# A change to a kernel

A Trainium2 kernel in raw Bass. Each change is traced through the code before it is run; then its result is given, and at the end why.

## The inputs

From the reference program:

~~~python
kernel_name = 'mk_lm_tower_d1_tok_ids1024_r4_ae53a8'
~~~

The reference program's inputs, by name, type and shape:

~~~text
x: int32 [16, 128]
mask_BS_i1_0: int32 [16, 128]
L0_tok_emb: float32 [28, 256]
L0_tok_pca_lookup: float32 [28, 20]
L0_tok_proj_w: float32 [20, 256]
L0_tok_proj_b: float32 [256]
L0_tok_fus_w: float32 [512, 256]
L0_tok_fus_b: float32 [256]
L0_tok_ln_g: float32 [256]
L0_tok_ln_b: float32 [256]
L0_attn_Wq: float32 [256, 256]
L0_attn_Wv: float32 [256, 256]
L0_attn_q_norm_w: float32 [16, 16]
L0_attn_v_norm_w: float32 [16, 16]
L0_ffn_w1: float32 [1024, 256]
L0_ffn_conv_w: float32 [1024, 1, 3]
L0_ffn_conv_b: float32 [1024]
L0_ffn_w2: float32 [256, 1024]
~~~

## The kernel

This version passes the check below. Parts that the changes do not touch are left out, as marked.

~~~python
import concourse.bass as bass
from concourse import mybir
from contextlib import ExitStack
F32 = mybir.dt.float32
F16 = mybir.dt.float16
I32 = mybir.dt.int32
I8 = mybir.dt.int8
ALU = mybir.AluOpType
ACT = mybir.ActivationFunctionType
AX = mybir.AxisListType
B, T, D = 16, 128, 256
V, PCA = 28, 20
NH, DH = 16, 16
HID = 1024
U = 2
NP = B // U
KC = D // 128
NJ = HID // 128
C = T // 2
NG = 4
EPS = 1e-5
RMS_EPS = 1e-8
# ... lines 23 to 25 left out
def lm_tower_kernel(nc, ids, mask, embT, pcaT, projwT, projb, fusw, fusb, ln_g, ln_b,
                    wqT, wvT, qw, vw, w1T, convw, convb, w2T, out):
    ctx = ExitStack()
    with ctx:
        def sb(name, shape, dt=F32):
            return ctx.enter_context(nc.sbuf_tensor(name, shape, dt))
        def pb(name):
            return ctx.enter_context(nc.psum_tensor(name, [128, 512], F32))
        def sem(name):
            return ctx.enter_context(nc.semaphore(name))
# ... lines 36 to 42 stand in the diff
        feat = sb("feat", [64, B * T])
        embT_s = sb("embT_s", [128, KC, V])
# ... lines 45 to 51 stand in the diff
        table = sb("table", [64, 2 * D])
# ... lines 53 to 55 left out
        vw_b = sb("vw_b", [128, D])
        qw_s = sb("qw_s", [128, KC])
        wq_s = sb("wq_s", [128, KC, D])
        wv_s = sb("wv_s", [128, KC, D])
        w1_s = sb("w1_s", [128, KC * HID])
        w2_s = sb("w2_s", [128, NJ * D])
# ... lines 62 to 67 left out
        cw_s = sb("cw_s", [128, NJ, 3])
        cw_x = sb("cw_x", [128, NJ, 3])
        cb_s = sb("cb_s", [128, NJ])
        ident = sb("ident", [128, 128])
        ident16 = sb("ident16", [128, 128], F16)
# ... lines 73 to 75 left out
        heads = sb("heads", [128, 8])
        parity = sb("parity", [128, 2])
# ... lines 78 to 84 stand in the diff
        ssf = sb("ssf", [128, U])
        var0 = sb("var0", [128, U])
        rstd0 = sb("rstd0", [128, U])
        bst = sb("bst", [128, U, 6])
        mv1 = sb("mv1", [128, U, 2])
        var1 = sb("var1", [128, U])
        rstd1 = sb("rstd1", [128, U])
        shift1 = sb("shift1", [128, U])
        X = sb("X", [128, U, D])
        XT = sb("XT", [128, KC, U, T])
        KM = sb("KM", [128, KC * U * 2, 2, C])
        QT = sb("QT", [128, KC, U, T])
# ... lines 97 to 113 stand in the diff
        var2 = sb("var2", [128, U])
# ... lines 115 to 123 left out
        xsT = sb("xsT", [128, 2 * U * KC * 128], F16)
# ... lines 125 to 138 left out
        PA = [pb("PA0"), pb("PA1")]
        PS = [pb("PS0"), pb("PS1")]
        PO = pb("PO")
        HB = [pb("PH0"), pb("PH1")]
        PY = pb("PY")
        def hidps(j):
            return HB[j % 2][:, 0:U * T]
        def stream(g, u):
            return h[:, bass.ds(g * (U * D) + u * D, D)]
# ... lines 148 to 150 left out
        ld_ids, ld_tab, ld_tab2, ld_att, ld_w1, ld_w2, ld_small = (sem(n) for n in (
# ... lines 152 to 178 stand in the diff
            "h_ps", "tap1_ok", "tap0_ok", "conv_ok", "silu_ok"))
        mx_c, mx_ok, mt_ps = sem("mx_c"), sem("mx_ok"), sem("mt_ps")
        b_c = sem("b_c")
        rb_ps, rb_ok, hs_ok, hq_ok, y_ps, y_ok, out_done = (sem(n) for n in (
            "rb_ps", "rb_ok", "hs_ok", "hq_ok", "y_ps", "y_ok", "out_done"))
        def wait(eng, s, value):
            if not (isinstance(value, int) and value <= 0):
                eng.wait_ge(s, value)
        def pipeline(eng, step):
            def pair(n):
# ... lines 189 to 195 left out
        def first(g):
            return 0 if isinstance(g, int) and g == 0 else None
        def on(stage, g, *part):
            if g is not None:
                stage(g, *part)
# ... lines 201 to 231 stand in the diff
                wait(sp, s_ps, 4 * g)
                sp.sem_inc(sp_seen, 1)
                wait(sp, qt_ok, g + 1)
                sp.sem_inc(sp_seen, 1)
                if isinstance(g, int) and g == 0:
                    wait(sp, vd_zero, 2)
# ... lines 238 to 250 left out
            def store(g):
                wait(sp, y_ok, g + 1)
                sp.dma_start(out[bass.ds(g * U, U), :, :].rearrange("b t d -> t b d"),
# ... lines 254 to 259 stand in the diff
            pipeline(sp, step)
            sp.wait_ge(out_done, 16 * NP)
        @block.gpsimd
        def _(pool):
            nc.gpsimd.iota(rowi[:, :], pattern=[[0, 1]], base=0, channel_multiplier=1).then_inc(pool_c, 1)
            nc.gpsimd.memset(tri128[:, :], 1.0).then_inc(pool_c, 1)
            nc.gpsimd.memset(ident[:, :], 1.0).then_inc(pool_c, 1)
            nc.gpsimd.memset(heads[:, :], 1.0).then_inc(pool_c, 1)
# ... lines 268 to 281 stand in the diff
            nc.gpsimd.memset(VD[:, :, :, :], 0.0).then_inc(vd_zero, 1)
# ... lines 283 to 312 stand in the diff
                    wait(pool, rb_ok, g + 1)
# ... lines 314 to 318 left out
            def add_tap(g, c):
                wait(pool, conv_ok, 8 * g + 2 * c + 2)
                part = hid[:, 2 * c:2 * c + 2, :, 1:T]
                nc.gpsimd.tensor_tensor(part, part, tap[:, c % 2, :, :, 0:T - 1], ALU.add).then_inc(tap0_ok, 1)
            def step(a, b, c, d):
# ... lines 324 to 327 left out
                on(quantise, d, 2)
# ... lines 329 to 357 stand in the diff
            def normalise(g):
                wait(act, shift1_ok, g + 1)
                wait(act, state_ps, g)
                for u in range(U):
                    ins = nc.scalar.activation(X[:, u, :], stream(g, u), ACT.Identity,
# ... lines 363 to 368 stand in the diff
                    ins = nc.scalar.activation(KM[:, :, r, :], PA[0][:, :].rearrange("p (n m) -> p n m", m=C),
                                               ACT.Copy, scale=parity[:, r:r + 1])
# ... lines 371 to 377 stand in the diff
                if isinstance(g, int) and g == 0:
                    wait(act, ld_att, 64)
                wait(act, qt_ps, g + 1)
                wait(act, qp_ok, 64 * g)
# ... lines 382 to 399 stand in the diff
                nc.scalar.activation(xs[:, 0, u, :], xq8[:, u, :], ACT.Copy, scale=adeq[:, u:u + 1]
                                     ).then_inc(xs_hi, 1)
# ... lines 402 to 408 stand in the diff
                wait(act, h_ps, 8 * g + j + 1)
                wait(act, hs_ok, 4 * g + j // 2 - 3)
                nc.scalar.activation(hid[:, j, :, :].rearrange("p u t -> p (u t)"), hidps(j), ACT.Identity,
                                     bias=cb_s[:, j:j + 1], scale=cw_x[:, j, 1:2])
# ... lines 413 to 467 left out
                on(take_xs, b)
# ... lines 469 to 484 stand in the diff
                             start=True, stop=True).then_inc(tab_ps, 1)
# ... lines 486 to 494 stand in the diff
            def transpose_x(g):
                wait(pe, x_ok, g + 1)
                for k in range(KC):
                    for u in range(U):
# ... lines 499 to 529 stand in the diff
                bank = PS[k]
# ... lines 531 to 537 stand in the diff
                        bank[:, b * 256:(b + 1) * 256],
                        KM[:, (k * U + u) * 2 + b, :, :].rearrange("p r m -> p (r m)"),
                        QP[:, k * U + u, :, b * C:(b + 1) * C],
                        start=True, stop=True)
# ... lines 542 to 548 stand in the diff
                        v = Vn[0:C, u, :].rearrange("p (r g e) -> p g r e", r=2, g=2 * NG)
                        ins = nc.tensor.matmul(PO[:, at:at + 128], X[0:C, u, k * 128:(k + 1) * 128],
                                               v[:, NG * k:NG * k + NG, :, :], start=True, stop=True)
                ins.then_inc(state_ps, 1)
            def attend(g, u, k):
                wait(pe, st_ok, 4 * g + 2 * u + k + 1)
# ... lines 555 to 558 left out
                for b in range(2):
# ... lines 560 to 562 left out
                    for r in range(NG):
                        hp = NG * k + r
                        v = VD[:, u, b, :].rearrange("p (r n) -> p r n", r=2)[:, :, hp * DH:(hp + 1) * DH]
                        ins = nc.tensor.matmul(
                            PO[b * C:(b + 1) * C, to + 32 * r:to + 32 * r + 32],
                            ST[k][:, (b * NG + r) * C:(b * NG + r + 1) * C], v,
                            start=(b == 0), stop=(b == 0 or r == NG - 1), skip_group_check=True)
# ... lines 570 to 579 stand in the diff
                            ins = nc.tensor.transpose(dst[:, h, u, k, :], xs[:, h, u, k * 128:(k + 1) * 128],
                                                      ident16[:, :])
                ins.then_inc(xst_ps, 1)
            def hidden(g, j):
# ... lines 584 to 588 left out
                for n, (h, k) in enumerate((h, k) for k in range(KC) for h in range(2)):
                    ins = nc.tensor.matmul(hidps(j), w1q[:, k, j * 128:(j + 1) * 128], xsT_v[:, h, :, k, :],
# ... lines 591 to 617 left out
            def step(a, b, c, d):
# ... lines 619 to 632 left out
                on(hidden, c, 3)
# ... lines 634 to 641 stand in the diff
                on(hidden, c, 7)
                on(weight_sums, first(a))
                on(turn_max, c)
                on(transpose_xs, b)
# ... lines 646 to 719 stand in the diff
                                        wmean[:, 0:1], 1.0 / XS, ALU.mult, ALU.mult).then_inc(w_ok, 1)
            def embed(g):
                wait(dve, rstd0_ok, g + 1)
                for u in range(U):
                    nc.vector.scalar_tensor_tensor(out=stream(g, u), in0=PA[u][:, D:2 * D], scalar=rstd0[:, u:u + 1],
                                                   in1=lnb_b[:, :], op0=ALU.mult, op1=ALU.add).then_inc(h1_ok, 1)
            def moments1(g):
                wait(dve, h1_ok, 2 * g + 2)
# ... lines 728 to 734 stand in the diff
                    nc.vector.bn_aggr(mv1[:, u, :], bst[:, u, :]).then_inc(mv1_ok, 1)
            def shift(g):
                wait(dve, rstd1_ok, g + 1)
                wait(dve, x_ok, g)
                nc.vector.scalar_tensor_tensor(out=shift1[:, :], in0=mv1[:, :, 0], scalar=-1.0, in1=rstd1[:, :],
# ... lines 740 to 774 stand in the diff
                nc.vector.tensor_tensor(BD[:, :, :], PO[:, :].rearrange("p (n c) -> p n c", c=128),
                                        bdmask[:, None, :].to_broadcast([128, U * KC, 128]), ALU.mult
                                        ).then_inc(bd_ok, 1)
            def mask_scores(g, u, k):
                wait(dve, s_ps, 4 * g + 2 * u + k + 1)
                wait(dve, av_ps, 4 * g + 2 * u + k - 1)
# ... lines 781 to 797 stand in the diff
                    nc.vector.bn_aggr(mv2[:, u, :], bst2[:, u, :]).then_inc(mv2_ok, 1)
            def normalise2(g):
                wait(dve, rstd2_ok, g + 1)
                for u in range(U):
                    nc.vector.tensor_scalar(xn[:, u, :], stream(g, u), mv2[:, u, 0:1],
                                            rstd2[:, u:u + 1], ALU.subtract, ALU.mult).then_inc(xn_ok, 1)
# ... lines 804 to 863 left out
            def step(a, b, c, d):
# ... lines 865 to 872 left out
# ... lines 873 to 882 stand in the diff
# ... lines 883 to 886 left out
# ... lines 887 to 901 stand in the diff
_INS = ["ids", "mask", "embT", "pcaT", "projwT", "projb", "fusw", "fusb", "ln_g", "ln_b",
        "wqT", "wvT", "qw", "vw", "w1T", "convw", "convb", "w2T"]
# ... lines 904 to 935 left out
~~~

## The check

Each version is built for the chip and then run in the instruction-level simulator with its race detector on. The run must end, and the outputs must be finite and agree with the reference within bounds. A version can fail by a data race, a semaphore race, a deadlock, NaN or inf, wrong values, a read of memory that it has not written, or a refusal by the build. The simulator fills memory that was never written with NaN and refuses most reads of bytes that still belong to an earlier tile. The race detector takes semaphore waits and drains, with what follows from them, as order. Queue order serves between TensorE's matmuls and transposes, except in the row-tile case below; on another engine it does not order a compute instruction's write after an earlier compute instruction's read, whatever the distance. It also counts as data races, when nothing orders them, two engines on one PSUM bank and 32-partition quadrant, reads included; two matmuls from different row tiles of one tiling mode into one bank and quadrant; and two Pool instructions in which different Q7 cores both read or both write the same 16 partitions, the cores being counted from each operand's start partition. A wait on an engine's compute instruction covers its earlier compute instructions. Most reads of SBUF or PSUM bytes last written under another tensor's name are refused, padding included.

## Change 1, to the kernel above

~~~diff
--- before.py
+++ after.py
@@ -36,7 +36,6 @@
         ids_b = sb("ids_b", [128, 512], I32)
         mask_b = sb("mask_b", [128, 512], I32)
         onehot = sb("onehot", [128, 512])
-        maskf = sb("maskf", [128, 512])
         hits = sb("hits", [128, 512])
         wsum = sb("wsum", [128, 512])
         wlen = sb("wlen", [128, 512])
@@ -45,7 +44,6 @@
         pcaT_s = sb("pcaT_s", [PCA, V])
         projwT_s = sb("projwT_s", [128, KC, PCA])
         projb_s = sb("projb_s", [128, KC])
-        projb_w = sb("projb_w", [128, KC, V])
         fusw_s = sb("fusw_s", [128, 2 * KC, D])
         fusb_s = sb("fusb_s", [1, D])
         pf_s = sb("pf_s", [PCA, D])
@@ -78,7 +76,7 @@
         bdmask = sb("bdmask", [128, 128])
         rowi = sb("rowi", [128, 1], I32)
         rowv = sb("rowv", [128, 1])
-        neghalf = sb("neghalf", [128, U])
+        neghalf = sb("neghalf", [128, 32])
         epsf = sb("epsf", [128, U])
         feat_p = sb("feat_p", [64, U * T])
         sq_junk = sb("sq_junk", [128, D])
@@ -97,17 +95,19 @@
         QP = sb("QP", [128, KC * U, NG, T])
         Qsq = sb("Qsq", [128, KC, U, T])
         Vsq = sb("Vsq", [128, U * D])
-        ss = sb("ss", [128, 64])
-        ssv = sb("ssv", [128, 64])
-        sneg = sb("sneg", [128, 64])
-        rsq = sb("rsq", [128, 64])
-        rr = sb("rr", [128, 64])
+        ssv = sb("ssv", [128, 32])
+        ssve = sb("ssve", [128, 32])
+        sneg = sb("sneg", [128, 32])
+        rsq = sb("rsq", [128, 32])
+        rrv = sb("rrv", [128, 32])
+        ssq = sb("ssq", [128, 32])
+        rrq = sb("rrq", [128, 32])
+        rrw = sb("rrw", [128, U, NH, DH])
         Vn = sb("Vn", [128, U, D])
         VD = sb("VD", [128, U, 2, D])
         BD = sb("BD", [128, U * KC, 128])
         ST = [sb(f"ST{k}", [128, 512]) for k in range(KC)]
         o1 = sb("o1", [128, U * D])
-        o2 = sb("o2", [128, U * D])
         h = sb("h", [128, B * D])
         bst2 = sb("bst2", [128, U, 6])
         mv2 = sb("mv2", [128, U, 2])
@@ -152,27 +152,29 @@
             "ld_ids", "ld_tab", "ld_tab2", "ld_att", "ld_w1", "ld_w2", "ld_small"))
         pool_c = sem("pool_c")
         dve_c = sem("dve_c")
+        row_c = sem("row_c")
         rows_ok = sem("rows_ok")
         feat_ok = sem("feat_ok")
         pf_ps, pf_ok, tab_ps, tab_ok = sem("pf_ps"), sem("pf_ok"), sem("tab_ps"), sem("tab_ok")
-        projb_ok = sem("projb_ok")
+        ld_pf, ident16_ok = sem("ld_pf"), sem("ident16_ok")
         wabs_ok, wsum_ps, w_ok = sem("wabs_ok"), sem("wsum_ps"), sem("w_ok")
-        vd_zero = sem("vd_zero")
+        vd_zero, mask_ok = sem("vd_zero"), sem("mask_ok")
         featp_ok = sem("featp_ok")
-        fused_ps, ssf_ok, rstd0_v, rstd0_ok = sem("fused_ps"), sem("ssf_ok"), sem("rstd0_v"), sem("rstd0_ok")
-        h1_ok, bn1_ok, mv1_ok, rstd1_v, rstd1_ok = (sem(n) for n in (
-            "h1_ok", "bn1_ok", "mv1_ok", "rstd1_v", "rstd1_ok"))
+        fused_ps, ssf_ok, rstd0_ok = sem("fused_ps"), sem("ssf_ok"), sem("rstd0_ok")
+        h1_ok, bn1_ok, mv1_ok, rstd1_ok = (sem(n) for n in (
+            "h1_ok", "bn1_ok", "mv1_ok", "rstd1_ok"))
         shift1_ok, rnd_ok = sem("shift1_ok"), sem("rnd_ok")
         bn1_seen, bn2_seen, sp_seen = sem("bn1_seen"), sem("bn2_seen"), sem("sp_seen")
+        var0_ok, var1_ok, var2_ok = sem("var0_ok"), sem("var1_ok"), sem("var2_ok")
         x_ok, xt_ps, xt_ok, km_ok = sem("x_ok"), sem("xt_ps"), sem("xt_ok"), sem("km_ok")
         qt_ps, v_ps, qt_ok, qsq_ok, vsq_ok = sem("qt_ps"), sem("v_ps"), sem("qt_ok"), sem("qsq_ok"), sem("vsq_ok")
-        ssq_ps, ss_ok = sem("ssq_ps"), sem("ss_ok")
-        rr_c = sem("rr_c")
+        ssq_ps, ssv_ok, ssq_ok, rrq_ok, rrw_ok = (sem(n) for n in ("ssq_ps", "ssv_ok", "ssq_ok", "rrq_ok", "rrw_ok"))
+        rrv_c = sem("rrv_c")
         qp_ok, vn_ok, vd_ok = sem("qp_ok"), sem("vn_ok"), sem("vd_ok")
         state_ps, bd_ok, s_ps, st_ok, av_ps = sem("state_ps"), sem("bd_ok"), sem("s_ps"), sem("st_ok"), sem("av_ps")
-        o1_ok, o2_ok, h2_ok = sem("o1_ok"), sem("o2_ok"), sem("h2_ok")
-        bn2_ok, mv2_ok, rstd2_v, rstd2_ok, xn_ok = (sem(n) for n in (
-            "bn2_ok", "mv2_ok", "rstd2_v", "rstd2_ok", "xn_ok"))
+        o1_ok, h2_ok = sem("o1_ok"), sem("h2_ok")
+        bn2_ok, mv2_ok, rstd2_ok, xn_ok = (sem(n) for n in (
+            "bn2_ok", "mv2_ok", "rstd2_ok", "xn_ok"))
         a_c = sem("a_c")
         xq_ok, xs_hi, xs_ok, xst_ps, xst_ok = (sem(n) for n in ("xq_ok", "xs_hi", "xs_ok", "xst_ps", "xst_ok"))
         h_ps, tap1_ok, tap0_ok, conv_ok, silu_ok = (sem(n) for n in (
@@ -201,31 +203,38 @@
         block = ctx.enter_context(nc.Block())
         @block.sync
         def _(sp):
-            for q in range(4):
-                sp.dma_start(ids_b[32 * q:32 * q + 32, :],
-                             ids[4 * q:4 * q + 4, :].rearrange("b t -> (b t)").partition_broadcast(32)
-                             ).then_inc(ld_ids, 16)
-                sp.dma_start(mask_b[32 * q:32 * q + 32, :],
-                             mask[4 * q:4 * q + 4, :].rearrange("b t -> (b t)").partition_broadcast(32)
-                             ).then_inc(ld_ids, 16)
+            for dst, src in ((ids_b, ids), (mask_b, mask)):
+                for q in range(4):
+                    sp.dma_start(dst[32 * q:32 * q + 32, :],
+                                 src[4 * q:4 * q + 4, :].rearrange("b t -> (b t)").partition_broadcast(32)
+                                 ).then_inc(ld_ids, 16)
+            sp.dma_start(wv_s[:, :, :], wvT.rearrange("(k p) n -> p k n", p=128)).then_inc(ld_att, 16)
             sp.dma_start(wq_s[:, :, :], wqT.rearrange("(k p) n -> p k n", p=128)).then_inc(ld_att, 16)
-            sp.dma_start(wv_s[:, :, :], wvT.rearrange("(k p) n -> p k n", p=128)).then_inc(ld_att, 16)
             sp.dma_start(qw_s[:, :], qw).then_inc(ld_att, 16)
             sp.dma_start(vw_b[:, :], vw.partition_broadcast(128)).then_inc(ld_att, 16)
-            sp.wait_ge(rows_ok, 1)
-            for q in range(4):
-                sp.dma_start(feat[0:32, 512 * q:512 * q + 512], onehot[32 * q:32 * q + 32, :]).then_inc(feat_ok, 16)
-                sp.dma_start(feat[32:64, 512 * q:512 * q + 512], wsum[32 * q:32 * q + 32, :]).then_inc(feat_ok, 16)
-            sp.dma_start(w1_s[:, :].rearrange("p (k n) -> p k n", k=KC),
-                         w1T.rearrange("(k p) n -> p k n", p=128)).then_inc(ld_w1, 16)
-            sp.dma_start(w2_s[:, :].rearrange("p (j n) -> p j n", j=NJ),
-                         w2T.rearrange("(j p) n -> p j n", p=128)).then_inc(ld_w2, 16)
-            sp.dma_start(cw_s[:, :, :], convw).then_inc(ld_small, 16)
-            sp.dma_start(cb_s[:, :], convb).then_inc(ld_small, 16)
+            def gather_features(_):
+                sp.wait_ge(rows_ok, 2)
+                for q in range(4):
+                    sp.dma_start(feat[0:32, 512 * q:512 * q + 512], onehot[32 * q:32 * q + 32, :]
+                                 ).then_inc(feat_ok, 16)
+                    sp.dma_start(feat[32:64, 512 * q:512 * q + 512], wsum[32 * q:32 * q + 32, :]
+                                 ).then_inc(feat_ok, 16)
+            def load_ffn(_):
+                sp.dma_start(w1_s[:, :].rearrange("p (k n) -> p k n", k=KC),
+                             w1T.rearrange("(k p) n -> p k n", p=128)).then_inc(ld_w1, 16)
+                sp.dma_start(w2_s[:, :].rearrange("p (j n) -> p j n", j=NJ),
+                             w2T.rearrange("(j p) n -> p j n", p=128)).then_inc(ld_w2, 16)
+                sp.dma_start(cw_s[:, :, :], convw).then_inc(ld_small, 16)
+                sp.dma_start(cb_s[:, :], convb).then_inc(ld_small, 16)
             def features(g):
+                if isinstance(g, int) and g == 0:
+                    wait(sp, rows_ok, 1)
+                    sp.dma_start(feat_p[0:32, :], onehot[0:32, 0:U * T]).then_inc(featp_ok, 16)
+                    sp.dma_start(feat_p[32:64, :], wsum[0:32, 0:U * T]).then_inc(featp_ok, 16)
+                    return
                 wait(sp, fused_ps, 2 * g)
                 sp.sem_inc(sp_seen, 1)
-                if isinstance(g, int) and g == 0:
+                if isinstance(g, int) and g == 1:
                     wait(sp, feat_ok, 128)
                 sp.dma_start(feat_p[:, :], feat[:, bass.ds(g * (U * T), U * T)]).then_inc(featp_ok, 16)
             def spread_q(g):
@@ -254,6 +263,8 @@
                              y[:, :, :]).then_inc(out_done, 16)
             def step(a, b, c, d):
                 on(features, a)
+                on(load_ffn, first(a))
+                on(gather_features, first(a))
                 on(spread_q, a)
                 on(store, d)
                 on(spread_v, a)
@@ -268,14 +279,15 @@
             nc.gpsimd.memset(ones[:, :], 1.0).then_inc(pool_c, 1)
             nc.gpsimd.memset(neghalf[:, :], -0.5).then_inc(pool_c, 1)
             nc.gpsimd.memset(epsf[:, :], EPS).then_inc(pool_c, 1)
-            pool.wait_ge(pool_c, 7)
+            nc.gpsimd.memset(table[:, :], 0.0).then_inc(pool_c, 1)
+            pool.wait_ge(pool_c, 8)
             nc.gpsimd.affine_select(out=ident[:, :], in_=ident[:, :], compare_op=ALU.is_equal, fill=0.0,
                                     base=0, pattern=[[-1, 128]], channel_multiplier=1).then_inc(pool_c, 1)
             nc.gpsimd.affine_select(out=tri128[:, :], in_=tri128[:, :], compare_op=ALU.is_ge, fill=0.0,
                                     base=0, pattern=[[1, 128]], channel_multiplier=-1).then_inc(pool_c, 1)
             nc.gpsimd.affine_select(out=heads[:, :], in_=heads[:, :], compare_op=ALU.is_ge, fill=0.0,
                                     base=0, pattern=[[-16, 8]], channel_multiplier=1).then_inc(pool_c, 1)
-            pool.wait_ge(pool_c, 10)
+            pool.wait_ge(pool_c, 11)
             nc.gpsimd.affine_select(out=heads[:, :], in_=heads[:, :], compare_op=ALU.is_ge, fill=0.0,
                                     base=15, pattern=[[16, 8]], channel_multiplier=-1).then_inc(pool_c, 1)
             nc.gpsimd.memset(QP[:, :, :, :], 0.0).then_inc(vd_zero, 1)
@@ -283,30 +295,37 @@
             def inv_root0(g):
                 wait(pool, ssf_ok, 2 * g + 2)
                 wait(pool, h1_ok, 2 * g)
-                nc.gpsimd.tensor_tensor(var0[:, :], ssf[:, :], epsf[:, :], ALU.add).then_inc(rstd0_v, 1)
-                wait(pool, rstd0_v, g + 1)
+                nc.gpsimd.tensor_tensor(var0[:, :], ssf[:, :], epsf[:, :], ALU.add).then_inc(var0_ok, 1)
+                wait(pool, var0_ok, g + 1)
                 nc.gpsimd.tensor_tensor(rstd0[:, :], var0[:, :], neghalf[:, 0:U], ALU.pow).then_inc(rstd0_ok, 1)
             def inv_root1(g):
                 wait(pool, mv1_ok, 2 * g + 2)
                 wait(pool, x_ok, g)
-                nc.gpsimd.tensor_tensor(var1[:, :], mv1[:, :, 1], epsf[:, :], ALU.add).then_inc(rstd1_v, 1)
-                wait(pool, rstd1_v, g + 1)
+                nc.gpsimd.tensor_tensor(var1[:, :], mv1[:, :, 1], epsf[:, :], ALU.add).then_inc(var1_ok, 1)
+                wait(pool, var1_ok, g + 1)
                 nc.gpsimd.tensor_tensor(rstd1[:, :], var1[:, :], neghalf[:, 0:U], ALU.pow).then_inc(rstd1_ok, 1)
-            def residual(g):
+            def inv_roots_q(g):
                 if isinstance(g, int) and g == 0:
                     wait(pool, ld_att, 64)
-                wait(pool, o1_ok, g + 1)
-                nc.gpsimd.tensor_tensor(o2[:, :].rearrange("p (u d) -> p u d", u=U),
-                                        o1[:, :].rearrange("p (u d) -> p u d", u=U),
-                                        vw_b[:, None, :].to_broadcast([128, U, D]), ALU.mult).then_inc(o2_ok, 1)
-                wait(pool, o2_ok, g + 1)
-                pair = h[:, bass.ds(g * (U * D), U * D)]
-                nc.gpsimd.tensor_tensor(pair, pair, o2[:, :], ALU.add).then_inc(h2_ok, 1)
+                wait(pool, ssq_ok, g + 1)
+                nc.gpsimd.tensor_tensor(rrq[:, :], ssq[:, :], neghalf[:, :], ALU.pow).then_inc(rrq_ok, 1)
+            def weigh_roots(g):
+                wait(pool, rrq_ok, g + 1)
+                wait(pool, o1_ok, 2 * g)
+                nc.gpsimd.tensor_tensor(rrw[:, :, :, :],
+                                        rrq[:, :].rearrange("p (u h) -> p u h", u=U)[:, :, :, None]
+                                        .to_broadcast([128, U, NH, DH]),
+                                        vw_b[:, :].rearrange("p (h e) -> p h e", h=NH)[:, None, :, :]
+                                        .to_broadcast([128, U, NH, DH]), ALU.mult).then_inc(rrw_ok, 1)
+            def residual(g, u):
+                wait(pool, o1_ok, 2 * g + u + 1)
+                nc.gpsimd.tensor_tensor(stream(g, u), stream(g, u), o1[:, u * D:(u + 1) * D], ALU.add
+                                        ).then_inc(h2_ok, 1)
             def inv_root2(g):
                 wait(pool, mv2_ok, 2 * g + 2)
                 wait(pool, xn_ok, 2 * g)
-                nc.gpsimd.tensor_tensor(var2[:, :], mv2[:, :, 1], epsf[:, :], ALU.add).then_inc(rstd2_v, 1)
-                wait(pool, rstd2_v, g + 1)
+                nc.gpsimd.tensor_tensor(var2[:, :], mv2[:, :, 1], epsf[:, :], ALU.add).then_inc(var2_ok, 1)
+                wait(pool, var2_ok, g + 1)
                 nc.gpsimd.tensor_tensor(rstd2[:, :], var2[:, :], neghalf[:, 0:U], ALU.pow).then_inc(rstd2_ok, 1)
             def quantise(g, c):
                 if c == 0:
@@ -329,29 +348,33 @@
                 on(add_tap, c, 1)
                 on(inv_root1, a)
                 on(quantise, d, 3)
-                on(residual, b)
+                on(residual, b, 0)
+                on(residual, b, 1)
                 on(add_tap, c, 2)
                 on(inv_root2, b)
                 on(add_tap, c, 3)
+                on(inv_roots_q, a)
+                on(weigh_roots, a)
             pipeline(pool, step)
         @block.scalar
         def _(act):
+            for dst, src in ((fusw_s[:, :, :], fusw.rearrange("(k p) n -> p k n", p=128)),
+                             (projwT_s[:, :, :], projwT.rearrange("(k p) f -> p k f", p=128))):
+                act.dma_start(dst, src).then_inc(ld_pf, 16)
             for dst, src in ((embT_s[:, :, :], embT.rearrange("(k p) v -> p k v", p=128)),
-                             (fusw_s[:, :, :], fusw.rearrange("(k p) n -> p k n", p=128)),
-                             (projwT_s[:, :, :], projwT.rearrange("(k p) f -> p k f", p=128)),
                              (projb_s[:, :], projb),
                              (fusb_s[:, :], fusb),
                              (pcaT_s[:, :], pcaT)):
                 act.dma_start(dst, src).then_inc(ld_tab, 16)
             act.dma_start(lng_b[:, :], ln_g.partition_broadcast(64)).then_inc(ld_tab2, 16)
             act.dma_start(lnb_b[:, :], ln_b.partition_broadcast(128)).then_inc(ld_tab2, 16)
+            act.wait_ge(pool_c, 9)
+            nc.scalar.activation(ident16[:, :], ident[:, :], ACT.Copy).then_inc(ident16_ok, 1)
             act.wait_ge(pf_ps, 1)
             nc.scalar.activation(pf_s[:, :], PA[0][0:PCA, 0:D], ACT.Copy).then_inc(pf_ok, 1)
-            act.wait_ge(pool_c, 8)
-            nc.scalar.activation(ident16[:, :], ident[:, :], ACT.Copy).then_inc(pf_ok, 1)
             def squares0(g, u):
                 wait(act, fused_ps, 2 * g + u + 1)
-                wait(act, rstd0_v, g)
+                wait(act, rstd0_ok, g)
                 wait(act, ssf_ok, 2 * g + u)
                 nc.scalar.activation(sq_junk[:, :], PA[u][:, 0:D], ACT.Square, scale=D ** -0.5,
                                      accum_out=ssf[:, u:u + 1]).then_inc(ssf_ok, 1)
@@ -363,6 +386,8 @@
                                                bias=shift1[:, u:u + 1], scale=rstd1[:, u:u + 1])
                 ins.then_inc(x_ok, 1)
             def split_parity(g):
+                if isinstance(g, int) and g == 0:
+                    wait(act, mask_ok, 1)
                 wait(act, xt_ps, g + 1)
                 wait(act, s_ps, 4 * g)
                 for r in range(2):
@@ -371,7 +396,7 @@
                 ins.then_inc(km_ok, 1)
             def take_xt(g):
                 wait(act, xt_ps, g + 1)
-                wait(act, v_ps, g)
+                wait(act, qt_ps, g)
                 nc.scalar.activation(XT[:, :, :, :].rearrange("p k u t -> p (k u t)"), PA[0][:, :],
                                      ACT.Copy).then_inc(xt_ok, 1)
             def take_q(g):
@@ -382,18 +407,18 @@
                 wait(act, av_ps, 4 * g)
                 for k in range(KC):
                     ins = nc.scalar.activation(QT[:, k, :, :].rearrange("p u t -> p (u t)"),
-                                               PA[1][:, k * U * T:(k + 1) * U * T], ACT.Copy,
+                                               PA[0][:, k * U * T:(k + 1) * U * T], ACT.Copy,
                                                scale=qw_s[:, k:k + 1])
                 ins.then_inc(qt_ok, 1)
             def square_q(g):
                 wait(act, qt_ps, g + 1)
                 wait(act, ssq_ps, g)
-                nc.scalar.activation(Qsq[:, :, :, :].rearrange("p k u t -> p (k u t)"), PA[1][:, :],
+                nc.scalar.activation(Qsq[:, :, :, :].rearrange("p k u t -> p (k u t)"), PA[0][:, :],
                                      ACT.Square, scale=DH ** -0.5).then_inc(qsq_ok, 1)
             def square_v(g):
                 wait(act, v_ps, g + 1)
-                wait(act, ss_ok, 2 * g)
-                nc.scalar.activation(Vsq[:, :], PA[0][:, :], ACT.Square, scale=DH ** -0.5).then_inc(vsq_ok, 1)
+                wait(act, ssv_ok, g)
+                nc.scalar.activation(Vsq[:, :], PA[1][:, :], ACT.Square, scale=DH ** -0.5).then_inc(vsq_ok, 1)
             def xs_high(g, u):
                 wait(act, xq_ok, 2 * g + u + 1)
                 wait(act, xst_ps, g)
@@ -402,7 +427,7 @@
             def take_xs(g):
                 wait(act, xst_ps, g + 1)
                 wait(act, h_ps, 8 * g)
-                nc.scalar.activation(xsT[:, :], PS[0][:, :].bitcast(F16), ACT.Copy).then_inc(xst_ok, 1)
+                nc.scalar.activation(xsT[:, :], HB[1][:, :].bitcast(F16), ACT.Copy).then_inc(xst_ok, 1)
             def taps(g, j):
                 if isinstance(g, int) and g == 0 and j == 0:
                     wait(act, w_ok, 3)
@@ -469,16 +494,16 @@
             pipeline(act, step)
         @block.tensor
         def _(pe):
-            pe.wait_ge(ld_tab, 96)
+            pe.wait_ge(ld_pf, 32)
             for k in range(KC):
                 ins = nc.tensor.matmul(PA[0][0:PCA, 0:D], projwT_s[:, k, :], fusw_s[:, KC + k, :],
                                        start=(k == 0), stop=(k == KC - 1))
             ins.then_inc(pf_ps, 1)
-            pe.wait_ge(projb_ok, 1)
+            pe.wait_ge(ld_tab, 64)
             for k in range(KC):
                 nc.tensor.matmul(PA[1][0:V, 0:D], embT_s[:, k, :], fusw_s[:, k, :], start=(k == 0), stop=False)
-                nc.tensor.matmul(PA[1][0:V, 0:D], projb_w[:, k, :], fusw_s[:, KC + k, :], start=False, stop=False)
-            pe.wait_ge(pool_c, 7)
+                nc.tensor.matmul(PA[1][0:V, 0:D], projb_s[:, k:k + 1].to_broadcast([128, V]), fusw_s[:, KC + k, :], start=False, stop=False)
+            pe.wait_ge(pool_c, 8)
             nc.tensor.matmul(PA[1][0:V, 0:D], ones[0:1, 0:V], fusb_s[:, :], start=False, stop=True)
             pe.wait_ge(pf_ok, 1)
             nc.tensor.matmul(PA[1][32:32 + V, 0:D], pcaT_s[:, :], pf_s[:, :],
@@ -486,9 +511,9 @@
             def fuse(g):
                 if isinstance(g, int) and g == 0:
                     wait(pe, tab_ok, 1)
-                wait(pe, featp_ok, 16 * (g + 1))
+                wait(pe, featp_ok, 16 * g + 32)
                 wait(pe, vn_ok, g)
-                wait(pe, ss_ok, 2 * g)
+                wait(pe, ssq_ok, g)
                 for u in range(U):
                     nc.tensor.matmul(PA[u][:, :], feat_p[:, u * T:(u + 1) * T], table[:, :],
                                      start=True, stop=True).then_inc(fused_ps, 1)
@@ -499,31 +524,32 @@
                         at = (k * U + u) * T
                         ins = nc.tensor.transpose(PA[0][:, at:at + T], X[:, u, k * 128:(k + 1) * 128], ident[:, :])
                 ins.then_inc(xt_ps, 1)
-            def project_q(g):
+            def project_v(g):
                 if isinstance(g, int) and g == 0:
                     wait(pe, ld_att, 64)
                 wait(pe, xt_ok, g + 1)
                 wait(pe, h1_ok, 2 * g + 2)
+                for u in range(U):
+                    for k in range(KC):
+                        ins = nc.tensor.matmul(PA[1][:, u * D:(u + 1) * D], XT[:, k, u, :], wv_s[:, k, :],
+                                               start=(k == 0), stop=(k == KC - 1))
+                ins.then_inc(v_ps, 1)
+            def project_q(g):
+                wait(pe, km_ok, g + 1)
                 for m in range(KC):
                     for k in range(KC):
-                        ins = nc.tensor.matmul(PA[1][:, m * U * T:(m + 1) * U * T],
+                        ins = nc.tensor.matmul(PA[0][:, m * U * T:(m + 1) * U * T],
                                                wq_s[:, k, m * 128:(m + 1) * 128],
                                                XT[:, k, :, :].rearrange("p u t -> p (u t)"),
                                                start=(k == 0), stop=(k == KC - 1))
                 ins.then_inc(qt_ps, 1)
-            def project_v(g):
-                wait(pe, km_ok, g + 1)
-                for u in range(U):
-                    for k in range(KC):
-                        ins = nc.tensor.matmul(PA[0][:, u * D:(u + 1) * D], XT[:, k, u, :], wv_s[:, k, :],
-                                               start=(k == 0), stop=(k == KC - 1))
-                ins.then_inc(v_ps, 1)
             def sum_q(g):
+                wait(pe, qt_ok, g + 1)
                 wait(pe, qsq_ok, g + 1)
                 for u in range(U):
                     for k in range(KC):
                         at = u * NH + k * 8
-                        ins = nc.tensor.matmul(PA[1][:, at:at + 8], Qsq[:, k, u, :], heads[:, :],
+                        ins = nc.tensor.matmul(PA[0][:, at:at + 8], Qsq[:, k, u, :], heads[:, :],
                                                start=True, stop=True)
                 ins.then_inc(ssq_ps, 1)
             def scores(g, u, k):
@@ -531,7 +557,6 @@
                 if u == 0 and k == 0:
                     wait(pe, km_ok, g + 1)
                     wait(pe, qp_ok, 64 * (g + 1))
-                    wait(pe, xst_ok, g)
                 wait(pe, st_ok, 4 * g + 2 * u + k - 1)
                 for b in range(2):
                     ins = nc.tensor.matmul(
@@ -542,7 +567,7 @@
                 ins.then_inc(s_ps, 1)
             def state(g):
                 wait(pe, vn_ok, g + 1)
-                wait(pe, o1_ok, g)
+                wait(pe, o1_ok, 2 * g)
                 for u in range(U):
                     for k in range(KC):
                         at = (u * KC + k) * 128
@@ -570,10 +595,10 @@
                 ins.then_inc(av_ps, 1)
             def transpose_xs(g):
                 wait(pe, xs_ok, 2 * g + 2)
-                wait(pe, st_ok, 4 * g + 4)
+                wait(pe, conv_ok, 8 * g)
                 if isinstance(g, int) and g == 0:
-                    wait(pe, pf_ok, 2)
-                dst = PS[0][:, :].bitcast(F16).rearrange("p (h u k t) -> p h u k t", h=2, u=U, k=KC)
+                    wait(pe, ident16_ok, 1)
+                dst = HB[1][:, :].bitcast(F16).rearrange("p (h u k t) -> p h u k t", h=2, u=U, k=KC)
                 for h in range(2):
                     for u in range(U):
                         for k in range(KC):
@@ -634,8 +659,8 @@
                 on(transpose_x, a)
                 on(hidden, c, 4)
                 on(down, d)
+                on(project_v, a)
                 on(project_q, a)
-                on(project_v, a)
                 on(hidden, c, 5)
                 on(hidden, c, 6)
                 on(sum_q, a)
@@ -646,74 +671,77 @@
             pipeline(pe, step)
         @block.vector
         def _(dve):
-            dve.wait_ge(pool_c, 7)
+            dve.wait_ge(pool_c, 8)
             for q in range(4):
                 ins = nc.vector.tensor_scalar(rowv[32 * q:32 * q + 32, :], rowi[32 * q:32 * q + 32, :],
                                               float(-32 * q), None, ALU.add)
-            ins.then_inc(dve_c, 1)
+            ins.then_inc(row_c, 1)
+            def rows(half):
+                at = slice(half * 256, half * 256 + 256)
+                def seqs(t):
+                    return t[:, at].rearrange("p (b t) -> p b t", b=2)
+                base = 1 + 9 * half
+                dve.wait_ge(row_c, base)
+                nc.vector.scalar_tensor_tensor(out=hits[:, at], in0=ids_b[:, at], scalar=rowv[:, 0:1],
+                                               in1=mask_b[:, at], op0=ALU.is_equal, op1=ALU.mult).then_inc(row_c, 1)
+                nc.vector.tensor_copy(wlen[:, at], mask_b[:, at]).then_inc(row_c, 1)
+                dve.wait_ge(row_c, base + 1)
+                nc.vector.tensor_copy(wsum[:, at], hits[:, at]).then_inc(row_c, 1)
+                for n, (src, dst) in enumerate(((mask_b, wlen), (hits, wsum))):
+                    dve.wait_ge(row_c, base + 2 + n)
+                    nc.vector.tensor_tensor(seqs(dst)[:, :, 1:T], seqs(dst)[:, :, 1:T], seqs(src)[:, :, 0:T - 1],
+                                            ALU.add).then_inc(row_c, 1)
+                for n, (src, dst) in enumerate(((mask_b, wlen), (hits, wsum))):
+                    dve.wait_ge(row_c, base + 4 + n)
+                    nc.vector.tensor_tensor(seqs(dst)[:, :, 0:T - 1], seqs(dst)[:, :, 0:T - 1], seqs(src)[:, :, 1:T],
+                                            ALU.add).then_inc(row_c, 1)
+                dve.wait_ge(row_c, base + 6)
+                nc.vector.tensor_scalar(wlen[:, at], wlen[:, at], 1.0, None, ALU.max).then_inc(row_c, 1)
+                nc.vector.tensor_scalar(onehot[:, at], ids_b[:, at], rowv[:, 0:1], None, ALU.is_equal)
+                dve.wait_ge(row_c, base + 8)
+                nc.vector.reciprocal(hits[:, at], wlen[:, at]).then_inc(row_c, 1)
+                dve.wait_ge(row_c, base + 9)
+                nc.vector.tensor_tensor(wsum[:, at], wsum[:, at], hits[:, at], ALU.mult).then_inc(rows_ok, 1)
             dve.wait_ge(ld_ids, 128)
-            nc.vector.tensor_copy(maskf[:, :], mask_b[:, :]).then_inc(dve_c, 1)
-            dve.wait_ge(dve_c, 2)
-            nc.vector.tensor_scalar(onehot[:, :], ids_b[:, :], rowv[:, 0:1], None, ALU.is_equal).then_inc(dve_c, 1)
-            nc.vector.scalar_tensor_tensor(out=hits[:, :], in0=ids_b[:, :], scalar=rowv[:, 0:1], in1=maskf[:, :],
-                                           op0=ALU.is_equal, op1=ALU.mult).then_inc(dve_c, 1)
-            def seqs(t):
-                return t[:, :].rearrange("p (b t) -> p b t", b=4)
-            for n, (src, dst) in enumerate(((maskf, wlen), (hits, wsum))):
-                dve.wait_ge(dve_c, 4 + 3 * n)
-                nc.vector.tensor_copy(dst[:, :], src[:, :]).then_inc(dve_c, 1)
-                dve.wait_ge(dve_c, 5 + 3 * n)
-                nc.vector.tensor_tensor(seqs(dst)[:, :, 1:T], seqs(dst)[:, :, 1:T], seqs(src)[:, :, 0:T - 1],
-                                        ALU.add).then_inc(dve_c, 1)
-                dve.wait_ge(dve_c, 6 + 3 * n)
-                nc.vector.tensor_tensor(seqs(dst)[:, :, 0:T - 1], seqs(dst)[:, :, 0:T - 1], seqs(src)[:, :, 1:T],
-                                        ALU.add).then_inc(dve_c, 1)
-            dve.wait_ge(dve_c, 10)
-            nc.vector.tensor_scalar(wlen[:, :], wlen[:, :], 1.0, None, ALU.max).then_inc(dve_c, 1)
-            dve.wait_ge(dve_c, 11)
-            nc.vector.reciprocal(hits[:, :], wlen[:, :]).then_inc(dve_c, 1)
-            dve.wait_ge(dve_c, 12)
-            nc.vector.tensor_tensor(wsum[:, :], wsum[:, :], hits[:, :], ALU.mult).then_inc(rows_ok, 1)
-            dve.wait_ge(ld_tab, 96)
-            nc.vector.tensor_copy(projb_w[:, :, :], projb_s[:, :, None].to_broadcast([128, KC, V])
-                                  ).then_inc(projb_ok, 1)
-            dve.wait_ge(pool_c, 11)
+            rows(0)
+            dve.wait_ge(pool_c, 12)
             nc.vector.tensor_copy(tri[0:C, :], tri128[0:C, 0:C])
             nc.vector.tensor_copy(tri[C:T, :], tri128[C:T, C:T])
             nc.vector.tensor_copy(bdmask[:, :].rearrange("p (h e) -> p h e", h=8),
                                   heads[:, :, None].to_broadcast([128, 8, DH]))
             nc.vector.tensor_reduce(parity[:, :], heads[:, :].rearrange("p (g r) -> p r g", r=2),
-                                    AX.X, ALU.add).then_inc(dve_c, 1)
-            nc.vector.memset(table[:, :], 0.0).then_inc(dve_c, 1)
+                                    AX.X, ALU.add).then_inc(mask_ok, 1)
             dve.wait_ge(tab_ps, 1)
-            dve.wait_ge(dve_c, 14)
+            dve.wait_ge(pool_c, 8)
             nc.vector.tensor_copy(table[0:V, 0:D], PA[1][0:V, 0:D])
             nc.vector.tensor_copy(table[32:32 + V, 0:D], PA[1][32:32 + V, 0:D]).then_inc(dve_c, 1)
-            dve.wait_ge(dve_c, 15)
+            dve.wait_ge(dve_c, 1)
             nc.vector.tensor_reduce(tsum[:, 0:1], table[:, 0:D], AX.X, ALU.add).then_inc(dve_c, 1)
-            dve.wait_ge(dve_c, 16)
+            dve.wait_ge(dve_c, 2)
             nc.vector.tensor_scalar(tsum[:, 1:2], tsum[:, 0:1], -1.0 / D, None, ALU.mult).then_inc(dve_c, 1)
-            dve.wait_ge(dve_c, 17)
+            dve.wait_ge(dve_c, 3)
             nc.vector.tensor_scalar(table[:, 0:D], table[:, 0:D], tsum[:, 1:2], None, ALU.add).then_inc(dve_c, 1)
-            dve.wait_ge(dve_c, 18)
+            dve.wait_ge(dve_c, 4)
             dve.wait_ge(ld_tab2, 32)
             nc.vector.tensor_tensor(table[:, D:2 * D], table[:, 0:D], lng_b[:, :], ALU.mult).then_inc(tab_ok, 1)
+            def rows_rest(_):
+                rows(1)
             def ternary_weights(_):
                 dve.wait_ge(wsum_ps, 1)
                 nc.vector.tensor_scalar(wmean[:, :], PY[:, 0:2], 1.0 / (D * HID), 1e-5, ALU.mult, ALU.max
                                         ).then_inc(dve_c, 1)
-                dve.wait_ge(dve_c, 19)
+                dve.wait_ge(dve_c, 5)
                 nc.vector.reciprocal(winv[:, :], wmean[:, :]).then_inc(dve_c, 1)
-                dve.wait_ge(dve_c, 20)
+                dve.wait_ge(dve_c, 6)
                 dve.wait_ge(ld_small, 32)
                 w1q_f = w1q[:, :, :].rearrange("p k n -> p (k n)")
                 w2q_f = w2q[:, :, :].rearrange("p j n -> p (j n)")
                 nc.vector.tensor_scalar(w8[:, :], w1_s[:, :], winv[:, 0:1], None, ALU.mult).then_inc(dve_c, 1)
-                dve.wait_ge(dve_c, 21)
+                dve.wait_ge(dve_c, 7)
                 nc.vector.tensor_scalar(w1q_f, w8[:, :], 1.0, -1.0, ALU.min, ALU.max).then_inc(w_ok, 1)
                 dve.wait_ge(w_ok, 1)
                 nc.vector.tensor_scalar(w8[:, :], w2_s[:, :], winv[:, 1:2], None, ALU.mult).then_inc(dve_c, 1)
-                dve.wait_ge(dve_c, 22)
+                dve.wait_ge(dve_c, 8)
                 nc.vector.tensor_scalar(w2q_f, w8[:, :], 1.0, -1.0, ALU.min, ALU.max).then_inc(w_ok, 1)
                 nc.vector.tensor_scalar(cw_x[:, :, :].rearrange("p j n -> p (j n)"),
                                         cw_s[:, :, :].rearrange("p j n -> p (j n)"),
@@ -728,7 +756,7 @@
                 dve.sem_inc(bn1_seen, 1)
                 for u in range(U):
                     nc.vector.bn_stats(bst[:, u, :], stream(g, u)).then_inc(bn1_ok, 1)
-                wait(dve, rstd1_v, g)
+                wait(dve, rstd1_ok, g)
                 for u in range(U):
                     wait(dve, bn1_ok, 2 * g + u + 1)
                     dve.sem_inc(bn1_seen, 1)
@@ -740,35 +768,36 @@
                                                op0=ALU.mult, op1=ALU.mult).then_inc(shift1_ok, 1)
             def sum_v(g):
                 wait(dve, vsq_ok, g + 1)
-                nc.vector.tensor_reduce(ss[:, 32:64], Vsq[:, :].rearrange("p (n e) -> p n e", e=DH),
-                                        AX.X, ALU.add).then_inc(ss_ok, 1)
+                nc.vector.tensor_reduce(ssv[:, :], Vsq[:, :].rearrange("p (n e) -> p n e", e=DH),
+                                        AX.X, ALU.add).then_inc(ssv_ok, 1)
             def take_sums(g):
                 wait(dve, ssq_ps, g + 1)
-                nc.vector.tensor_copy(ss[:, 0:32], PA[1][:, 0:32]).then_inc(ss_ok, 1)
-            def inv_roots_qv(g, n):
+                wait(dve, rrq_ok, g)
+                nc.vector.tensor_scalar(ssq[:, :], PA[0][:, 0:32], RMS_EPS, None, ALU.add).then_inc(ssq_ok, 1)
+            def inv_roots_v(g, n):
                 if n == 0:
-                    wait(dve, ss_ok, 2 * g + 2)
-                    wait(dve, o1_ok, g)
-                    nc.vector.tensor_scalar(ssv[:, :], ss[:, :], RMS_EPS, None, ALU.add).then_inc(rr_c, 1)
-                    nc.vector.tensor_scalar(sneg[:, :], ss[:, :], -0.5, -0.5 * RMS_EPS, ALU.mult, ALU.add
-                                            ).then_inc(rr_c, 1)
-                    wait(dve, rr_c, 12 * g + 1)
-                    nc.vector.tensor_scalar(rr[:, :].bitcast(I32), ssv[:, :].bitcast(I32), -0.5, float(0x5F3759DF),
-                                            ALU.mult, ALU.add).then_inc(rr_c, 1)
+                    wait(dve, ssv_ok, g + 1)
+                    nc.vector.tensor_scalar(ssve[:, :], ssv[:, :], RMS_EPS, None, ALU.add).then_inc(rrv_c, 1)
+                    nc.vector.tensor_scalar(sneg[:, :], ssv[:, :], -0.5, -0.5 * RMS_EPS, ALU.mult, ALU.add
+                                            ).then_inc(rrv_c, 1)
+                    wait(dve, rrv_c, 12 * g + 1)
+                    nc.vector.tensor_scalar(rrv[:, :].bitcast(I32), ssve[:, :].bitcast(I32), -0.5, float(0x5F3759DF),
+                                            ALU.mult, ALU.add).then_inc(rrv_c, 1)
                 else:
-                    wait(dve, rr_c, 12 * g + 3 * n)
-                    nc.vector.tensor_tensor(rsq[:, :], rr[:, :], rr[:, :], ALU.mult).then_inc(rr_c, 1)
-                    wait(dve, rr_c, 12 * g + 3 * n + 1)
-                    nc.vector.tensor_tensor(rsq[:, :], rsq[:, :], sneg[:, :], ALU.mult).then_inc(rr_c, 1)
-                    wait(dve, rr_c, 12 * g + 3 * n + 2)
-                    nc.vector.scalar_tensor_tensor(out=rr[:, :], in0=rsq[:, :], scalar=1.5, in1=rr[:, :],
-                                                   op0=ALU.add, op1=ALU.mult).then_inc(rr_c, 1)
+                    wait(dve, rrv_c, 12 * g + 3 * n)
+                    nc.vector.tensor_tensor(rsq[:, :], rrv[:, :], rrv[:, :], ALU.mult).then_inc(rrv_c, 1)
+                    wait(dve, rrv_c, 12 * g + 3 * n + 1)
+                    nc.vector.tensor_tensor(rsq[:, :], rsq[:, :], sneg[:, :], ALU.mult).then_inc(rrv_c, 1)
+                    wait(dve, rrv_c, 12 * g + 3 * n + 2)
+                    nc.vector.scalar_tensor_tensor(out=rrv[:, :], in0=rsq[:, :], scalar=1.5, in1=rrv[:, :],
+                                                   op0=ALU.add, op1=ALU.mult).then_inc(rrv_c, 1)
             def scale_v(g):
-                wait(dve, rr_c, 12 * g + 12)
+                wait(dve, rrv_c, 12 * g + 12)
                 wait(dve, vd_ok, 64 * g)
+                wait(dve, state_ps, g)
                 nc.vector.tensor_tensor(Vn[:, :, :].rearrange("p u (n e) -> p (u n) e", e=DH),
-                                        PA[0][:, :].rearrange("p (n e) -> p n e", e=DH),
-                                        rr[:, 32:64, None].to_broadcast([128, 32, DH]), ALU.mult).then_inc(vn_ok, 1)
+                                        PA[1][:, :].rearrange("p (n e) -> p n e", e=DH),
+                                        rrv[:, :, None].to_broadcast([128, 32, DH]), ALU.mult).then_inc(vn_ok, 1)
             def mask_state(g):
                 wait(dve, state_ps, g + 1)
                 wait(dve, av_ps, 4 * g)
@@ -781,17 +810,18 @@
                 nc.vector.tensor_tensor(ST[k][:, :].rearrange("p (n l) -> p n l", l=C),
                                         PS[k][:, :].rearrange("p (n l) -> p n l", l=C),
                                         tri[:, None, :].to_broadcast([128, 2 * NG, C]), ALU.mult).then_inc(st_ok, 1)
-            def scale_out(g):
-                wait(dve, av_ps, 4 * g + 4)
-                wait(dve, o2_ok, g)
-                nc.vector.tensor_tensor(o1[:, :].rearrange("p (n e) -> p n e", e=DH),
-                                        PO[:, :].rearrange("p (n e) -> p n e", e=DH),
-                                        rr[:, 0:32, None].to_broadcast([128, 32, DH]), ALU.mult).then_inc(o1_ok, 1)
-            def moments2(g):
-                wait(dve, h2_ok, g + 1)
-                for u in range(U):
-                    nc.vector.bn_stats(bst2[:, u, :], stream(g, u)).then_inc(bn2_ok, 1)
-                wait(dve, rstd2_v, g)
+            def scale_out(g, u):
+                if u == 0:
+                    wait(dve, av_ps, 4 * g + 4)
+                    wait(dve, rrw_ok, g + 1)
+                wait(dve, h2_ok, 2 * g + u - 1)
+                nc.vector.tensor_tensor(o1[:, u * D:(u + 1) * D], PO[:, u * D:(u + 1) * D],
+                                        rrw[:, u, :, :].rearrange("p h e -> p (h e)"), ALU.mult).then_inc(o1_ok, 1)
+            def moments2(g, u):
+                wait(dve, h2_ok, 2 * g + u + 1)
+                nc.vector.bn_stats(bst2[:, u, :], stream(g, u)).then_inc(bn2_ok, 1)
+            def variances2(g):
+                wait(dve, rstd2_ok, g)
                 for u in range(U):
                     wait(dve, bn2_ok, 2 * g + u + 1)
                     dve.sem_inc(bn2_seen, 1)
@@ -873,10 +903,13 @@
                 on(embed, a)
                 on(moments1, a)
                 on(conv, c, 3)
-                on(scale_out, b)
+                on(scale_out, b, 0)
+                on(scale_out, b, 1)
                 on(shift, a)
                 on(conv, c, 4)
-                on(moments2, b)
+                on(moments2, b, 0)
+                on(moments2, b, 1)
+                on(variances2, b)
                 on(conv, c, 5)
                 on(hid_max, c, 0)
                 on(finish, d)
@@ -887,15 +920,16 @@
                 on(conv, c, 6)
                 on(sum_v, a)
                 on(take_sums, a)
-                on(inv_roots_qv, a, 0)
+                on(inv_roots_v, a, 0)
                 on(xs_low, b, 0)
-                on(inv_roots_qv, a, 1)
+                on(inv_roots_v, a, 1)
                 on(xs_low, b, 1)
-                on(inv_roots_qv, a, 2)
+                on(inv_roots_v, a, 2)
                 on(conv, c, 7)
-                on(inv_roots_qv, a, 3)
+                on(inv_roots_v, a, 3)
                 on(scale_v, a)
                 on(ternary_weights, first(a))
+                on(rows_rest, first(a))
                 on(hid_max, c, 1)
                 on(hid_scales, c)
             pipeline(dve, step)
~~~

### Trace

1. Hunks in order.
 - Buffers: `maskf`, `projb_w`, `o2`, `ss`, `rr` go. `ssv`, `ssve`, `rrv`, `ssq`, `rrq`, `rrw` come. `neghalf` grows to 32 columns.
 - Semaphores: `row_c`, `ld_pf`, `ident16_ok`, `mask_ok`, `var*_ok` and the split `ssv_ok`/`ssq_ok`/`rrq_ok`/`rrw_ok` are new.
 - SP: input loads are reordered, pair 0 takes its features directly, and the gather and FFN loads move into step 0.
 - Pool: zeroes `table`, runs `inv_roots_q` and `weigh_roots`, and does the residual per `u`.
 - ACT: load order, early `ident16`, Q read from PA[0], V from PA[1], xs transposes from HB[1].
 - PE: broadcast `projb_s`, `project_v` before `project_q`, `transpose_xs` into HB[1].
 - DVE: `rows` in halves, roots for V only, `scale_out` and `moments2` per `u`.

2. `row_c` count. `rowv` makes it 1. In `rows(0)`, base=1: hits 2, wlen copy 3, wsum copy 4, first adds 5 and 6, second adds 7 and 8, max 9, reciprocal 10. The waits are 2 for the wsum copy, 3 and 4 for the first adds, 5 and 6 for the second, 7 for max, 9 for the reciprocal, 10 for the product. The overwrite of `hits` waits 9, past its last reader at 8. Second base is 1+9=10, equal to the total reached. `onehot` has no increment, but `rows_ok` comes from a later DVE instruction and covers it. Int32 `mask_b` beside fp32 operands is legal, since DVE converts streams to fp32.

3. Pair 0 features. `onehot[0:32, 0:256]` is sequences 0 and 1, columns written by half 0. Two DMAs bring `featp_ok` to 32. Fuse waits `16*g+32`: 32, 48, 64, up to 144 at g=7, and each later pair adds 16. Feature loads for g=1 wait `feat_ok` 128 = 8 x 16. Is g=1 an int there? The pipeline body is left out, but its four stages use None for absent ones, and a steady loop with all four present cannot begin before a=3. The wait is emitted. `rows(1)` touches columns 256:512 only, disjoint from pair 0's DMAs.

4. Does `gather_features` block for ever? It waits `rows_ok` 2, which DVE supplies at `rows_rest(0)`, after `ternary_weights`. That needs `wsum_ps`, hence the FFN loads, and `load_ffn` precedes the gather on SP. Behind the gather stand `spread_q(0)` and `spread_v(0)`. DVE in step 0 waits `vd_ok` 0, and ACT's `take_q(0)` waits `qp_ok` 0. Among the printed stages, scores for pair 0 needs `qp_ok` 64, and so does `take_q(1)`; the call line of scores is left out. No printed cycle.

5. `pool_c`. Eight instructions up to `table` give 8; the three selects give 11; the last on heads gives 12. ACT waits 9 for `ident`, PE and DVE wait 8, DVE waits 12 before `parity`. PE's use of `ident` in `transpose_x` follows `x_ok`, issued by ACT after its wait for 9. PE's `heads` follows the DVE wait for 12 through `tab_ok`. `table` is zeroed by Pool before DVE's copies, which wait 8.

6. Setup matmuls. `ld_pf` 32 covers `projwT_s` and `fusw_s`; `ld_tab` 64 covers the other four. The stationary `projb_s` column with step 0 names 28 equal columns, the values `projb_w` held; it stays an element step inside the partition. `dve_c` runs 1,2,3,4, then 5,6,7,8 in `ternary_weights`, matching every wait.

7. PA banks. Transposes fill PA[0]; `project_v` writes PA[1] after `xt_ok` and `h1_ok` 2g+2; `project_q` overwrites PA[0] after `km_ok` g+1. Could ACT take Q before splitting parity? The call order is left out and cannot be settled here. `sum_q` overwrites PA[0] after both `qt_ok` and `qsq_ok`. DVE reads it after `ssq_ps`. Next fuse waits `ssq_ok` g and `vn_ok` g; `vn_ok` follows `vsq_ok`, so ACT's PA[1] read is past too. `take_xt` waits `qt_ps` g, now the later XT reader. No two engines meet on a bank.

8. V roots. `rrv_c` adds 3 per n, 12 per g: g=3 begins at 36 and waits 37, 39..47, 48. Is `rrv` overwritten while `scale_v(g-1)` reads it? `ssv_ok` g+1 comes from `sum_v(g)`, later on DVE, and covers it. `ssv`'s own old reader is covered through `vsq_ok`, `v_ps` and the wait on embed(g). `Vn` waits `state_ps` g and `vd_ok` 64g.

9. Q roots. `take_sums` waits `rrq_ok` g before rewriting `ssq`. `inv_roots_q(g)` rewrites `rrq`, read by `weigh_roots(g-1)` on Pool: its wait is `ssq_ok` g+1, and DVE issued `take_sums(g)` after `scale_out(g-1,0)` had waited `rrw_ok` g. That orders it. `rrw` is rewritten after `o1_ok` 2g. Three free dimensions match `add_tap`'s Pool operand. `vw_b` is behind `ld_att` 64. The product PO*(rrq*vw) equals the old value up to rounding, with indices (u,h,e) unchanged.

10. Output halves. `scale_out(g,u)` needs `residual(g-1,u)`, which is `h2_ok` 2(g-1)+u+1 = 2g+u-1, the value waited. At g=7,u=1 that is 14, and the eighth pair brings 16. `moments2` waits 2g+u+1. `bst2` rewriting follows an `h2_ok` rooted in a later DVE `scale_out`. `state` waits `o1_ok` 2g, both halves. `variances2` waits `rstd2_ok` g, and `bn2_ok` covers old DVE readers of `mv2`.

11. HB[1]. Old contents are hidden tiles with odd j of pair g-1; `conv_ok` 8g means all eight convs are done. ACT's tap reads are partly left out; no printed line shows one escaping. 2*2*2*128=1024 fp16 fill the 2 KiB bank exactly. DVE's `conv(c,7)` does not depend on anything PE issues after `transpose_xs` in the printed order. The dropped `xst_ok` and `st_ok` waits concerned PS[0], which the transposes no longer use. `hidden`'s waits are left out, but it reads `xsT`, whose producer is also HB[1]'s reader. `turn_max`'s bank is not printed.

12. SBUF shrinks: two 2 KiB buffers go and one comes. Space is no issue. The riskiest access is the xs transpose into HB[1], closed by `wait(pe, conv_ok, 8 * g)`; next is the gather stalling SP, closed by `load_ffn` preceding it. Every printed count matches, so the forecast is a pass, with residual doubt over ACT's call order and the unprinted bank uses.

Verdict before the run: it passes the check (chance of passing: 79 in 100).

### Result

The version passed the check.

## Why change 1 passed

A near version deadlocked:

~~~text
DeadlockException: Deadlock detected!
simulate(): machine quiescent with 11 timeline(s) still parked — deadlock:
  Core 0: DVE waits for PL, PL waits for DVE.
  The program has branches, so an instruction said to be still to come may never run.
  Core 0: DVE is stuck at I-2155 (BNStats, kernel.py:822): h2_ok (Sem163) is 0 and must be >= 1. PL I-259 (TensorTensor, kernel.py:322) would add 1, but comes 3 instructions after I-254, where PL is stuck; 9 more instructions would add to it.
[cut]
~~~

From that version to this one:

~~~diff
--- before.py
+++ after.py
@@ -349,6 +349,4 @@
                 on(inv_root1, a)
                 on(quantise, d, 3)
-                on(inv_roots_q, a)
-                on(weigh_roots, a)
                 on(residual, b, 0)
                 on(residual, b, 1)
@@ -356,4 +354,6 @@
                 on(inv_root2, b)
                 on(add_tap, c, 3)
+                on(inv_roots_q, a)
+                on(weigh_roots, a)
             pipeline(pool, step)
         @block.scalar
~~~

The easiest place to break is Pool's issue order in a step. DVE issues `on(moments2, b, 0)` before `on(take_sums, a)`. `moments2` waits `h2_ok`, which Pool's `residual(b, u)` supplies; `take_sums` supplies the `ssq_ok` that `inv_roots_q(a)` awaits with `wait(pool, ssq_ok, g + 1)`. Pool must therefore issue both residuals first. This version does: `on(residual, b, 0)` and `on(residual, b, 1)` stand ahead of `on(inv_roots_q, a)` and `on(weigh_roots, a)`, which close the step. `scale_out(b, 0)` still finds `rrw_ok` b+1, since `weigh_roots` for that pair ran at the end of the preceding step.

The near version had the two root stages ahead of the residuals. Its message shows DVE at a BNStats with `h2_ok` 0, needing 1: `moments2(0, 0)`, with a=1. Pool stood at I-254, ahead of I-259, the TensorTensor that would add 1. The message does not name Pool's wait; from the code it is likely `ssq_ok` 2 in `inv_roots_q(1)`, whose increment `take_sums(1)` stands behind the blocked BNStats. The deciding rule comes from the code: a `wait_ge` holds everything behind it in its engine's stream, so the two orders formed a cycle.

The trace in hindsight. The forecast was right, but no step reached the deciding point. Step 9 checked the counts of `rrq_ok`, `ssq_ok` and `rrw_ok`, and step 10 those of `h2_ok`; neither set Pool's call order beside DVE's, although both orders are printed. Step 12 ranked the HB[1] transpose and the SP gather as riskiest and passed over this cycle.

On recounting, step 1 is wrong on one small point: it lists `ssv` among the buffers that come, while the diff only narrows an existing `ssv` from 64 columns to 32. Step 3's start of the steady loop, step 7's ACT call order, and step 11's `hidden` waits, ACT tap reads and `turn_max` bank rested on left-out lines or a guess. The pass settles for the simulator that these give no deadlock or race; it settles nothing about the chip.

To carry over. When a pipelined kernel gains a stage that waits on another engine's work for the newer pair, compare both engines' call orders within one step: the stage must not stand ahead of work that the other engine awaits before it can signal.
